# Chunked memory updates, top-two expert mixture, convolutions and a gated recurrence

A Trainium2 kernel in raw Bass, and a series of changes to it. Each change is traced through the code, then its result is given.

The kernel keeps tokens in SBUF and runs one instruction stream per engine, the streams ordered against each other by named semaphores. A memory loop of 16 steps updates the state `P` and `M`: the tensor engine forms products in the eight PSUM banks of `bk`, the vector and scalar engines work on them, and `gpsimd` makes the decayed copies and prefetches the next step. Expert layers and convolutions follow, with norms whose square roots come from the scalar engine. A recurrence of 256 steps closes the kernel: its states go into the ring `hring` of 32 slots, `gpsimd` saves each half of 16 slots into `hist`, and `h_new` and `h_saved` order the writes against the saves. The tensor engine then transposes `hist` and the vector engine adds it to `xs`.

## The inputs

The reference program's inputs, by name, type and shape:

~~~text
x: float32 [4, 16, 16, 64]
L0_conv_Wq: float32 [64, 64]
L0_conv_Wk: float32 [64, 64]
L0_conv_Wv: float32 [64, 64]
L0_conv_w_lr: float32 [64]
L0_conv_w_forget: float32 [64]
L0_conv_w_eta: float32 [64]
L0_conv_w1_0: float32 [64, 128]
L0_conv_w2_0: float32 [128, 64]
L0_conv_w1_1: float32 [64, 128]
L0_conv_w2_1: float32 [128, 64]
L0_ffn_Wr: float32 [64, 8]
L0_ffn_br: float32 [8]
L0_ffn_ln_g: float32 [8, 64]
L0_ffn_ln_b: float32 [8, 64]
L0_ffn_W1: float32 [8, 64, 256]
L0_ffn_b1: float32 [8, 256]
L0_ffn_W2: float32 [8, 256, 64]
L0_ffn_b2: float32 [8, 64]
L1_conv_w1: float32 [1, 1, 64, 16]
L1_conv_b1: float32 [1, 1, 1, 16]
L1_conv_w2: float32 [3, 3, 64, 16]
L1_conv_b2: float32 [1, 1, 1, 16]
L1_conv_w3: float32 [1, 1, 64, 1]
L1_conv_b3: float32 [1, 1, 1, 1]
L1_ffn_U_i: float32 [64, 64]
L1_ffn_V_i: float32 [64, 64]
L1_ffn_b_i: float32 [64]
L1_ffn_U_f: float32 [64, 64]
L1_ffn_V_f: float32 [64, 64]
L1_ffn_b_f: float32 [64]
L1_ffn_U_c: float32 [64, 64]
L1_ffn_V_c: float32 [64, 64]
L1_ffn_b_c: float32 [64]
L1_ffn_U_o: float32 [64, 64]
L1_ffn_V_o: float32 [64, 64]
L1_ffn_b_o: float32 [64]
~~~

## The kernel

This version passes the check below. Parts that the changes do not touch are left out, as marked.

~~~python
from contextlib import ExitStack
import concourse.bass as bass
from concourse import mybir
import numpy as np
F32 = mybir.dt.float32
ALU = mybir.AluOpType
ACT = mybir.ActivationFunctionType
AX = mybir.AxisListType.X
B, T, C, D = 4, 16, 16, 64
DE = 128
NTOK = B * T * C
NT = NTOK // 128
E, H, HC = 8, 256, 2
W = 16
S = W * W
PADW = W + 2
KAPPA = 0.044715
RT2PI = float(np.sqrt(2.0 / np.pi))
LSTM_UN = 32
MEM_UN = 4
TP = T + MEM_UN
def wide(ap, n):
    return bass.AP(ap.tensor, ap.offset, [*ap.ap, [0, n]])
def mid(ap, n):
    return bass.AP(ap.tensor, ap.offset, [ap.ap[0], [0, n], *ap.ap[1:]])
def build(nc, i_, out):
    with ExitStack() as ctx:
        def sb(name, shape):
            return ctx.enter_context(nc.sbuf_tensor(name, shape, F32))
        names = {}
        def sem(name):
            if name not in names:
                names[name] = ctx.enter_context(nc.semaphore(name))
            return names[name]
        bk = ctx.enter_context(nc.psum_tensor("bk", [128, 8, 512], F32))
        ident = sb("ident", [128, 128])
        wqkv = sb("wqkv", [D, 3 * D])
# ... lines 38 to 62 left out
        st = sb("st", [128, NT])
        rs = sb("rs", [128, NT])
        sd = sb("sd", [128, NT])
        nt = sb("nt", [128, 2 * NT])
        qkv2 = sb("qkv2", [128, NT, 2])
        xnT = sb("xnT", [D, NTOK])
        gS = sb("gS", [3, NTOK])
# ... lines 70 to 73 left out
        qksq = sb("qksq", [128, NT, 2 * D])
        qkr = sb("qkr", [128, NT, 2])
        KK = sb("KK", [128, NT, 2 * D])
        QV = sb("QV", [128, NT, 2 * D])
# ... lines 78 to 84 left out
        mem = sb("mem", [128, 5 * B * 2 * DE])
        def part(base, n, k):
            return mem[:, base:base + n * k].rearrange("p (n k) -> p n k", n=n)
        WB = B * 2 * DE
        P = part(0, B, 2 * DE)
        M = part(WB, B, 2 * DE)
        Me = part(2 * WB, B, 2 * DE)
        Pf = part(3 * WB, B, 2 * DE)
        Q = part(4 * WB, B, 2 * DE)
# ... lines 94 to 113 left out
        FW = sb("FW", [128, 2 * DE])
# ... lines 115 to 117 left out
        XT = KK
        x2A = sb("x2A", [D + 1, NTOK])
        t1T = sb("t1T", [128, NTOK])
        L = sb("L", [128, NT, E])
# ... lines 122 to 137 left out
        c1b = sb("c1b", [D + 1, D + 1])
        xcT = x2A
        img = [sb(f"img{n}", [128, PADW, PADW]) for n in range(2)]
        zim = [sb(f"zim{n}", [128, PADW, PADW]) for n in range(2)]
        rz = [sb(f"rz{n}", [128, S]) for n in range(2)]
        sc0 = sb("sc0", [128, NT, D])
        A3 = part(3 * WB, NT, D)
        prod = part(3 * WB + NT * D, NT, D)
        sc1 = part(4 * WB, NT, D)
        t3T = part(0, S + 2 * LSTM_UN, B)[0:D + 1]
        hring = sb("hring", [D + 1, LSTM_UN, B])
        hist = part((S + 2 * LSTM_UN) * B, S + LSTM_UN, B)[0:D]
        lvh = sb("lvh", [D + 1, 3, D])
        gp = sb("gp", [D, B, 3])
        og = sb("og", [D, B])
        cs = [sb(f"cs{n}", [D, B, 3]) for n in range(2)]
        warm = sb("warm", [1, 2])
        def inner(t):
            return t[:, 1:1 + W, 1:1 + W]
        block = ctx.enter_context(nc.Block())
        @block.sync
        def _(sp):
            sp.dma_start(xs[:, :, :], i_["x"]).then_inc(sem("ld_x"), 16)
            for dst, key, s in ((ident[:, :], "ident", "ld_id"), (wqkv[:, :], "wqkv", "ld_a"), (wgate[:, :], "wgate", "ld_a"),
                                (gaff[:, :], "gaff", "ld_g"), (gsel[:, :, :], "gsel", "ld_g"), (memw[:, :], "memw", "ld_m"),
                                (lng[:, :], "lng", "ld_w1"), (lnb[:, :], "lnb", "ld_w1"), (w1[:, :, :], "w1", "ld_w1"),
                                (w2[:, :, :, :], "w2", "ld_w2"), (b2[:, :], "b2", "ld_w2"),
                                (wr[D:128, :], "wr", "ld_r"), (br[:, :], "br", "ld_r"), (notfirst[:, :], "notfirst", "ld_r"),
                                (c1p[:, :, :], "c1p", "ld_c1"), (c1last[:, :], "c1last", "ld_c1"),
                                (w3[:, :], "w3", "ld_3"), (b3[:, :], "b3", "ld_3"), (cb2[:, :], "cb2", "ld_3"),
                                (lu[:, :, :], "lu", "ld_l"), (lv[:, :, :], "lv", "ld_l"),
                                (cw[:, :, :, :], "cw", "ld_cw")):
                sp.dma_start(dst, i_[key]).then_inc(sem(s), 16)
            sp.wait_ge(sem("x_done"), 1)
            sp.dma_start(out, xs[:, :, :]).then_inc(sem("stored"), 16)
            sp.wait_ge(sem("stored"), 16)
        @block.gpsimd
        def _(pool):
            for t in (*kcur, g1T, h1T, dT, dh1T, da1T):
                nc.gpsimd.memset(t[:, :, :], 0.0)
            nc.gpsimd.memset(M[:, :, :], 0.0)
            nc.gpsimd.memset(gates[:, :, :, :], 0.0)
            nc.gpsimd.memset(lrtok[:, :], 0.0)
            nc.gpsimd.memset(kk[:, :, S:], 0.0)
            nc.gpsimd.memset(vT[:, :, S:], 0.0)
            nc.gpsimd.memset(sc0[:, :, :], 0.0)
            nc.gpsimd.memset(gp[:, :, :], 0.0)
            for t in (*img, *zim):
                nc.gpsimd.memset(t[:, :, :], 0.0)
            nc.gpsimd.memset(warm[:, :], 0.0).then_inc(sem("cleared"), 1)
            def prefetch(t, n):
                nc.gpsimd.tensor_copy(kcur[n][:, :, 0:C], kview(kk, t))
                nc.gpsimd.tensor_copy(vcur[n][:, :, :], kview(vT, t))
                nc.gpsimd.tensor_copy(gcur[n][:, :, :], gates[:, :, :, bass.ds(t, 1)].rearrange("p g b o -> p g (b o)"))
                nc.gpsimd.tensor_copy(lrcur[n][:, :], lrtok[:, bass.ds(t, 1)]).then_inc(sem("pre"), 1)
            def kview(tile, t, lo=0):
                return tile[lo:128, :, bass.ds(t * C, C)]
            pool.wait_ge(sem("cleared"), 1)
            pool.wait_ge(sem("ld_w1"), 48)
            nc.gpsimd.tensor_tensor(w1g[0:D, :, :], w1[0:D, :, :], wide(lng[:, :], H), ALU.mult).then_inc(sem("w1g"), 1)
            pool.wait_ge(sem("gates"), 5)
            pool.wait_ge(sem("kkT"), 4)
            prefetch(0, 0)
            with nc.gpsimd.Fori(0, T, MEM_UN) as i:
                for u in range(MEM_UN):
                    t = i + u
                    n = u % 2
                    pool.wait_ge(sem("pre"), t + 1)
                    pool.wait_ge(sem("m_new"), t + 1)
                    nc.gpsimd.tensor_tensor(Me[:, :, :], M[:, :, :], wide(gcur[n][:, 0, :], 2 * DE), ALU.mult)
                    nc.gpsimd.tensor_tensor(Pf[:, :, :], P[:, :, :], wide(gcur[n][:, 1, :], 2 * DE),
                                            ALU.mult).then_inc(sem("decayed"), 1)
                    prefetch(t + 1, 1 - n)
            HU = LSTM_UN // 2
            nc.gpsimd.memset(hring[:, :, :], 0.0).then_inc(sem("h_saved"), HU)
            with nc.gpsimd.Fori(0, S, LSTM_UN) as i:
                for u in (0, HU):
                    pool.wait_ge(sem("h_new"), i + (u + HU + 1))
                    nc.gpsimd.tensor_copy(hist[:, bass.ds(i + u, HU), :], hring[0:D, u:u + HU, :]).then_inc(sem("h_saved"), HU)
        @block.tensor
        def _(pe):
            up = ident[64:128, 64:128]
            pe.wait_ge(sem("ld_id"), 16)
            pe.wait_ge(sem("ln"), 1)
            for n in range(NT):
                ins = nc.tensor.transpose(bk[0:D, n // 4, (n % 4) * 128:(n % 4 + 1) * 128], xn[:, n, :], ident[:, :])
                if n % 4 == 3:
                    ins.then_inc(sem("xnT_ps"), 1)
            pe.wait_ge(sem("ld_a"), 32)
            pe.wait_ge(sem("xnT"), 2)
            for n in range(2):
                nc.tensor.matmul(bk[0:3, 2 + n, :], wgate[:, :], xnT[:, n * 512:(n + 1) * 512], start=True,
                                 stop=True).then_inc(sem("glog"), 1)
            for n in range(NT):
                ins = nc.tensor.matmul(bk[:, 4 + n // 2, (n % 2) * 192:(n % 2 + 1) * 192],
                                       xnT[:, n * 128:(n + 1) * 128], wqkv[:, :], start=True, stop=True)
                if n % 2 == 1:
                    ins.then_inc(sem("qkv_ps"), 1)
            pe.wait_ge(sem("KK"), 1)
            for n in range(NT):
                ins = nc.tensor.transpose(bk[:, n // 4, (n % 4) * 128:(n % 4 + 1) * 128], KK[:, n, :], ident[:, :])
            ins.then_inc(sem("kkT_ps"), 1)
            pe.wait_ge(sem("QV"), 2)
            for n in range(NT):
                ins = nc.tensor.transpose(bk[:, 4 + n // 4, (n % 4) * 128:(n % 4 + 1) * 128], QV[:, n, :], ident[:, :])
            ins.then_inc(sem("qvT_ps"), 1)
            pe.wait_ge(sem("ld_g"), 32)
            pe.wait_ge(sem("glin"), 1)
            for g in range(3):
                ins = nc.tensor.matmul(bk[:, 2, g * B * T:(g + 1) * B * T], gsel[:, g, :], glin[:, :], start=True, stop=True)
            ins.then_inc(sem("gate_ps"), 1)
            pe.wait_ge(sem("ps_clear"), 1)
            with nc.tensor.Fori(0, T, MEM_UN) as i:
                for u in range(MEM_UN):
                    t1 = i + (u + 1)
                    kc = kcur[u % 2]
                    pe.wait_ge(sem("pre"), t1)
                    pe.wait_ge(sem("p1_new"), t1)
                    for b in range(B):
                        ins = nc.tensor.matmul(bk[:, 0, b * C:(b + 1) * C], P[0:D, b, 0:DE], kc[0:D, b, 0:C],
                                               start=True, stop=True)
                    ins.then_inc(sem("a0T"), 1)
                    for b in range(B):
                        ins = nc.tensor.matmul(bk[32 * b:32 * b + C, 1, 0:DE], kc[0:D, b, 0:C], P[0:D, b, 0:DE],
                                               start=True, stop=True)
                    ins.then_inc(sem("a0tok"), 1)
                    nc.tensor.transpose(bk[:, 3, 128:128 + D], kc[0:D, :, :].rearrange("p b c -> p (b c)"),
                                        ident[0:D, 0:D]).then_inc(sem("ktok_ps"), 1)
                    pe.wait_ge(sem("ld_id"), 16)
                    pe.wait_ge(sem("m_new"), t1)
                    for b in range(B):
                        ins = nc.tensor.transpose(bk[0:D, 4, b * DE:(b + 1) * DE], P[:, b, DE + D:2 * DE], ident[:, :])
                    ins.then_inc(sem("w21T_ps"), 1)
                    pe.wait_ge(sem("g0T"), t1)
# ... lines 272 to 295 left out
                    pe.wait_ge(sem("w21T"), t1)
                    pe.wait_ge(sem("dT"), t1)
                    for b in range(B):
                        ins = nc.tensor.matmul(bk[:, 2, 128 + b * C:128 + (b + 1) * C], w21T[64:128, b, :],
                                               dT[64:128, b, 0:C], start=True, stop=True)
                    ins.then_inc(sem("dg1_ps"), 1)
                    pe.wait_ge(sem("ld_id"), 16)
                    pe.wait_ge(sem("g0tok"), t1)
                    pe.wait_ge(sem("a0y"), t1)
                    nc.tensor.transpose(bk[:, 1, 128:128 + D], dT[64:128, :, :].rearrange("p b c -> p (b c)"),
                                        up).then_inc(sem("dtok_ps"), 1)
                    pe.wait_ge(sem("w11T"), t1)
                    pe.wait_ge(sem("da1T"), t1)
                    for b in range(B):
                        ins = nc.tensor.matmul(bk[64:128, 2, 192 + b * C:192 + (b + 1) * C], w11T[:, b, :],
                                               da1T[:, b, 0:C], start=True, stop=True)
                    ins.then_inc(sem("dh1_ps"), 1)
                    pe.wait_ge(sem("dtok"), t1)
                    nc.tensor.transpose(bk[:, 1, 192:192 + DE], da1T[:, :, :].rearrange("p b c -> p (b c)"),
                                        ident[:, :]).then_inc(sem("da1tok_ps"), 1)
                    pe.wait_ge(sem("ld_id"), 16)
                    pe.wait_ge(sem("w20T"), t1)
                    pe.wait_ge(sem("dh1T"), t1)
                    for b in range(B):
                        ins = nc.tensor.matmul(bk[32 * b:32 * b + C, 2, 256:256 + DE], dh1T[64:128, b, 0:C],
                                               w20T[64:128, b, :], start=True, stop=True)
                    ins.then_inc(sem("dg0_ps"), 1)
                    pe.wait_ge(sem("ld_id"), 16)
                    pe.wait_ge(sem("da1tok"), t1)
                    nc.tensor.transpose(bk[:, 1, 320:320 + D], dh1T[64:128, :, :].rearrange("p b c -> p (b c)"),
                                        up).then_inc(sem("dh1tok_ps"), 1)
                    pe.wait_ge(sem("hgtok"), t1)
                    for b in range(B):
                        r = slice(32 * b, 32 * b + C)
                        nc.tensor.matmul(bk[:, 4 + b, 192:256], hgtok[r, D:D + DE], dtok[r, :], start=True, stop=True)
# ... lines 331 to 389 left out
            pe.wait_ge(sem("ld_w2"), 32)
            def up_proj(hf):
                for e in range(E):
                    for c in range(HC):
                        k = hf * E * HC + e * HC + c
                        if k >= 4:
                            pe.wait_ge(sem("hT"), k - 3)
                        nc.tensor.matmul(bk[:, 4 + k % 4, :], w1g[:, e, c * 128:(c + 1) * 128],
                                         x2A[:, hf * 512:(hf + 1) * 512], start=True, stop=True).then_inc(sem("hid_ps"), 1)
            def down_proj(hf):
                pe.wait_ge(sem("hT"), (hf + 1) * E * HC)
                for j in range(4):
                    n = hf * 4 + j
                    if n >= 2:
                        pe.wait_ge(sem("yw"), n - 1)
                    for e in range(E):
                        for c in range(HC):
                            ins = nc.tensor.matmul(bk[:, 2 + n % 2, e * D:(e + 1) * D], hT[:, e, c, j * 128:(j + 1) * 128],
                                                   w2[:, e, c, :], start=(c == 0), stop=(c == HC - 1))
                    ins.then_inc(sem("y_ps"), 1)
# ... lines 410 to 428 left out
            for g in range(2):
# ... lines 430 to 432 left out
                ins.then_inc(sem("c1out"), 1)
            def taps(bank, kind, src, first, last):
                for k in range(9):
                    ins = nc.tensor.matmul(bk[:, bank, 0:S], cw[:, kind, k, :], src[:, k // 3:k // 3 + W, k % 3:k % 3 + W],
                                           start=(first and k == 0), stop=(last and k == 8), skip_group_check=True)
                return ins
# ... lines 439 to 450 left out
                pe.wait_ge(sem("rz"), g + 1)
                for c in range(2):
                    ins = nc.tensor.transpose(bk[:, 2 + g, c * 128:(c + 1) * 128], rz[g][:, c * 128:(c + 1) * 128], ident[:, :])
                ins.then_inc(sem("A3_ps"), 1)
            pe.wait_ge(sem("ln"), 3)
            for n in range(NT):
                ins = nc.tensor.transpose(bk[0:D, 4 + n // 4, (n % 4) * 128:(n % 4 + 1) * 128], xn[:, n, :], ident[:, :])
                if n % 4 == 3:
                    ins.then_inc(sem("t3T_ps"), 1)
            pe.wait_ge(sem("ld_l"), 32)
            pe.wait_ge(sem("t3T"), 3)
            HU = LSTM_UN // 2
            def inputs_part(par, t):
                for g in range(3):
                    nc.tensor.matmul(bk[0:D, 3 * par + g, 0:HU * B], lu[:, g, :], t3T[:, bass.ds(t, HU), :] if not isinstance(t, int)
                                     else t3T[:, t:t + HU, :], start=True, stop=False, skip_group_check=True)
            inputs_part(0, 0)
            pe.wait_ge(sem("h_saved"), HU)
            with nc.tensor.Fori(0, S, LSTM_UN) as i:
                for u in range(LSTM_UN):
                    pe.wait_ge(sem("h_new"), i + (u + 1))
                    for g in range(3):
                        nc.tensor.matmul(bk[0:D, 3 * (u // HU) + g, (u % HU) * B:(u % HU + 1) * B], lvh[:, g, :],
                                         hring[:, (u - 1) % LSTM_UN, :], start=False, stop=True,
                                         skip_group_check=True).then_inc(sem(f"gate{g}_ps"), 1)
                    if u == 1:
                        inputs_part(1, i + HU)
                    if u == HU + 1:
                        inputs_part(0, i + 2 * HU)
            pe.wait_ge(sem("h_saved"), S + HU)
            for n in range(NT):
                b, c = n // 2, n % 2
                ins = nc.tensor.transpose(bk[:, 7, n * D:(n + 1) * D], hist[:, c * 128:(c + 1) * 128, b], ident[0:D, 0:D])
            ins.then_inc(sem("hs_ps"), 1)
        @block.scalar
        def _(act):
            def table(f):
                nc.scalar.activation(warm[:, 0:1], warm[:, 1:2], f)
            def root(n):
                act.wait_ge(sem("var"), n)
                nc.scalar.activation(sd[:, :], rs[:, :], ACT.Sqrt).then_inc(sem("std"), 1)
            act.wait_ge(sem("cleared"), 1)
            table(ACT.Sqrt)
            root(1)
            for n in range(2):
                act.wait_ge(sem("xnT_ps"), n + 1)
                nc.scalar.copy(xnT[:, n * 512:(n + 1) * 512], bk[0:D, n, :]).then_inc(sem("xnT"), 1)
            act.wait_ge(sem("qkv_ps"), 4)
            qkv = bk[:, 4:8, 0:384].rearrange("p k (n c) -> p k n c", n=2)
            nc.scalar.activation(qksq[:, :, :].rearrange("p (k n) c -> p k n c", n=2), qkv[:, :, :, 0:2 * D],
                                 ACT.Square).then_inc(sem("qksq"), 1)
            nc.scalar.copy(QV[:, :, D:2 * D].rearrange("p (k n) c -> p k n c", n=2), qkv[:, :, :, 2 * D:3 * D]).then_inc(sem("QV"), 1)
            act.wait_ge(sem("qk_sq"), 1)
            nc.scalar.activation(qkr[:, :, :], qkv2[:, :, :], ACT.Sqrt).then_inc(sem("qk_n"), 1)
            table(ACT.Gelu_apprx_tanh)
            for n in range(2):
                act.wait_ge(sem("glog"), n + 1)
                nc.scalar.activation(gS[:, n * 512:(n + 1) * 512], bk[0:3, 2 + n, :], ACT.Tanh, scale=0.5).then_inc(sem("gS"), 1)
            act.wait_ge(sem("kkT_ps"), 1)
            for n in range(2):
                nc.scalar.copy(kk[:, 2 * n:2 * n + 2, 0:S], bk[:, n, :].rearrange("p (b s) -> p b s", b=2)).then_inc(sem("kkT"), 1)
            act.wait_ge(sem("qvT_ps"), 1)
            for n in range(2):
                nc.scalar.copy(vT[:, 2 * n:2 * n + 2, 0:S], bk[:, 4 + n, :].rearrange("p (b s) -> p b s", b=2)).then_inc(sem("kkT"), 1)
            for n in range(2):
                nc.scalar.copy(qq[0:D, n * 512:(n + 1) * 512], bk[0:D, 4 + n, :])
                nc.scalar.copy(qq[64:128, n * 512:(n + 1) * 512], bk[0:D, 4 + n, :]).then_inc(sem("qq"), 1)
            with nc.scalar.Fori(0, T, MEM_UN) as i:
                for u in range(MEM_UN):
                    t1 = i + (u + 1)
                    lr = lrcur[u % 2][:, 0:1]
# ... lines 522 to 529 left out
                    act.wait_ge(sem("a0u"), t1)
                    nc.scalar.activation(a0t[:, :], a0u[:, :], ACT.Tanh, scale=RT2PI * KAPPA).then_inc(sem("a0t"), 1)
                    act.wait_ge(sem("w21T_ps"), t1)
                    nc.scalar.mul(w21T[64:128, :, :].rearrange("p b e -> p (b e)"), bk[0:D, 4, :], 0.5).then_inc(sem("w21T"), 1)
# ... lines 534 to 541 left out
                    act.wait_ge(sem("a1u"), t1)
                    nc.scalar.activation(a1t[:, :], a1u[:, :], ACT.Tanh, scale=RT2PI * KAPPA).then_inc(sem("a1t"), 1)
                    act.wait_ge(sem("a1t"), t1)
                    nc.scalar.activation(a1s[:, :], a1t[:, :], ACT.Square).then_inc(sem("a1tq"), 1)
# ... lines 546 to 564 left out
            for n in range(2):
                act.wait_ge(sem("f_a1"), n + 1)
                nc.scalar.activation(g1F[:, n * 512:(n + 1) * 512], bk[:, 6 + n, :], ACT.Gelu_apprx_tanh).then_inc(sem("f_g1"), 1)
            table(ACT.Sqrt)
            root(2)
            root(3)
            table(ACT.Gelu)
            for n in range(2):
                act.wait_ge(sem("XT_ps"), n + 1)
                nc.scalar.copy(t1T[64:128, n * 512:(n + 1) * 512], bk[64:128, 2 + n, :]).then_inc(sem("t1T"), 1)
                nc.scalar.copy(x2A[0:D, n * 512:(n + 1) * 512], bk[0:D, 2 + n, :]).then_inc(sem("x2A"), 1)
            def gelus(hf):
                if hf == 1:
                    act.wait_ge(sem("y_ps"), 4)
                for k in range(hf * E * HC, (hf + 1) * E * HC):
                    e, c = k % (E * HC) // HC, k % HC
                    act.wait_ge(sem("hid_ps"), k + 1)
                    nc.scalar.activation(hT[:, e, c, :], bk[:, 4 + k % 4, :], ACT.Gelu).then_inc(sem("hT"), 1)
            act.wait_ge(sem("md"), 1)
            nc.scalar.activation(p1[:, :], md[:, :], ACT.Tanh, scale=0.5).then_inc(sem("p12"), 1)
            gelus(0)
            act.wait_ge(sem("W8T_ps"), 1)
            for n in range(2):
                nc.scalar.copy(W8T[:, n * 512:(n + 1) * 512], bk[0:E, n, :]).then_inc(sem("W8T"), 1)
            gelus(1)
            table(ACT.Sqrt)
            root(4)
            for n in range(2):
                act.wait_ge(sem("xcT_ps"), n + 1)
                nc.scalar.copy(xcT[0:D, n * 512:(n + 1) * 512], bk[0:D, 4 + n, :]).then_inc(sem("xcT"), 1)
            for g in range(2):
                act.wait_ge(sem("c1out"), g + 1)
                nc.scalar.activation(inner(img[g]), bk[:, 2 + g, 0:S].rearrange("p (y x) -> p y x", x=W), ACT.Relu).then_inc(sem("img"), 1)
            act.wait_ge(sem("ld_3"), 48)
            act.wait_ge(sem("z"), 2)
            nc.scalar.activation(rz[0][:, :], bk[:, 0, 0:S], ACT.Relu, bias=cb2[:, 0:1]).then_inc(sem("rz"), 1)
            act.wait_ge(sem("z_ps"), 4)
            nc.scalar.activation(rz[1][:, :], bk[:, 1, 0:S], ACT.Relu, bias=cb2[:, 0:1]).then_inc(sem("rz"), 1)
            root(5)
            table(ACT.Tanh)
            act.wait_ge(sem("rec_init"), 1)
            HU = LSTM_UN // 2
            with nc.scalar.Fori(0, S, LSTM_UN) as i:
                for u in range(LSTM_UN):
                    t1 = i + (u + 1)
                    cols = slice((u % HU) * B, (u % HU + 1) * B)
                    bank = 3 * (u // HU)
                    act.wait_ge(sem("gate0_ps"), t1)
                    nc.scalar.activation(gp[:, :, 0:2], wide(bk[0:D, bank, cols], 2), ACT.Tanh)
                    act.wait_ge(sem("gate1_ps"), t1)
                    nc.scalar.activation(bk[0:D, 6, 1:3 * B:3], bk[0:D, bank + 1, cols], ACT.Tanh, scale=0.5).then_inc(sem("in_gate"), 1)
                    act.wait_ge(sem("gate2_ps"), t1)
                    nc.scalar.activation(og[:, :], bk[0:D, bank + 2, cols], ACT.Tanh, scale=0.5)
                    act.wait_ge(sem("c_new"), t1)
                    nc.scalar.activation(bk[0:D, 6, 16:16 + B], cs[u % 2][:, :, 2], ACT.Tanh, scale=0.5).then_inc(sem("tanh_c"), 1)
        @block.vector
        def _(dve):
            links, norms = [0], [0]
            def link(ins):
                links[0] += 1
                ins.then_inc(sem("dve"), 1)
                dve.wait_ge(sem("dve"), links[0])
            def newton(y, v, tmp):
                link(nc.vector.tensor_tensor(tmp, y, y, ALU.mult))
                link(nc.vector.scalar_tensor_tensor(tmp, tmp, -0.5, v, ALU.mult, ALU.mult))
                link(nc.vector.scalar_tensor_tensor(y, tmp, 1.5, y, ALU.add, ALU.mult))
            def norm(src, dst, eps, signal):
                link(nc.vector.tensor_reduce(st[:, :], src, AX, ALU.add))
                link(nc.vector.tensor_scalar(st[:, :], st[:, :], -1.0 / D, None, ALU.mult))
                link(nc.vector.tensor_tensor(xc[:, :, :], src, wide(st[:, :], D), ALU.add))
                link(nc.vector.tensor_tensor(xq[:, :, :], xc[:, :, :], xc[:, :, :], ALU.mult))
                link(nc.vector.tensor_reduce(rs[:, :], xq[:, :, :], AX, ALU.add))
                nc.vector.tensor_scalar(rs[:, :], rs[:, :], 1.0 / D, eps, ALU.mult, ALU.add).then_inc(sem("var"), 1)
                norms[0] += 1
                dve.wait_ge(sem("std"), norms[0])
                link(nc.vector.reciprocal(sd[:, :], sd[:, :]))
                newton(sd[:, :], rs[:, :], nt[:, 0:NT])
                ins = nc.vector.tensor_tensor(dst, xc[:, :, :], wide(sd[:, :], D), ALU.mult)
                if signal:
                    ins.then_inc(sem(signal), 1)
# ... lines 645 to 648 left out
            dve.wait_ge(sem("qksq"), 1)
            link(nc.vector.tensor_reduce(qkr[:, :, :], qksq[:, :, :].rearrange("p n (a c) -> p n a c", a=2), AX, ALU.add))
            nc.vector.tensor_scalar(qkv2[:, :, :], qkr[:, :, :], 1e-24, None, ALU.max).then_inc(sem("qk_sq"), 1)
            dve.wait_ge(sem("qk_n"), 1)
            link(nc.vector.reciprocal(qkr[:, :, :], qkr[:, :, :]))
            newton(qkr[:, :, :], qkv2[:, :, :], nt[:, :].rearrange("p (n a) -> p n a", a=2))
            qkv = bk[:, 4:8, 0:384].rearrange("p k (n c) -> p k n c", n=2)
            def unit(dst, a):
                return nc.vector.tensor_tensor(dst.rearrange("p (k n) c -> p k n c", n=2), qkv[:, :, :, a * D:(a + 1) * D],
                                               wide(qkr[:, :, a].rearrange("p (k n) -> p k n", n=2), D), ALU.mult)
            unit(KK[:, :, 0:D], 1)
            unit(KK[:, :, D:2 * D], 1).then_inc(sem("KK"), 1)
# ... lines 661 to 664 left out
            nc.vector.tensor_scalar(glin[:, :], gsum[:, :], gaff[:, 0:1], gaff[:, 1:2], ALU.mult, ALU.add).then_inc(sem("glin"), 1)
            dve.wait_ge(sem("cleared"), 1)
            dve.wait_ge(sem("gate_ps"), 1)
            nc.vector.tensor_copy(gates[:, :, :, 0:T], bk[:, 2, 0:3 * B * T].rearrange("p (g b t) -> p g b t", g=3, b=B)).then_inc(sem("gates"), 1)
# ... lines 669 to 741 left out
            link(nc.vector.tensor_tensor(L[:, :, :], bk[:, 0, 0:NT * E].rearrange("p (n e) -> p n e", n=NT), mid(br[:, :], NT), ALU.add))
            def first_max(src, m, pick):
                link(nc.vector.tensor_reduce(m[:, :], src[:, :, :], AX, ALU.max))
                link(nc.vector.tensor_tensor(eq[:, :, :], src[:, :, :], wide(m[:, :], E), ALU.is_equal))
                flat = "p n e -> p (n e)"
                link(nc.vector.tensor_tensor_scan(cum[:, :, :].rearrange(flat), notfirst[:, :], eq[:, :, :].rearrange(flat),
                                                  0.0, ALU.mult, ALU.add))
                link(nc.vector.scalar_tensor_tensor(pick[:, :, :], cum[:, :, :], 1.0, eq[:, :, :], ALU.is_equal, ALU.mult))
# ... lines 750 to 758 left out
            nc.vector.tensor_tensor(W8[:, :, :], pick1[:, :, :], pick2[:, :, :], ALU.add).then_inc(sem("W8"), 1)
            def combine(hf):
                for j in range(4):
                    n = hf * 4 + j
                    dve.wait_ge(sem("y_ps"), n + 1)
                    nc.vector.tensor_tensor(yw[n % 2][:, :, :], bk[:, 2 + n % 2, :].rearrange("p (e d) -> p e d", e=E),
                                            wide(W8[:, n, :], D), ALU.mult).then_inc(sem("yw"), 1)
                    dve.wait_ge(sem("yw"), n + 1)
                    nc.vector.tensor_reduce(ysum[:, n, :], yw[n % 2][:, :, :].rearrange("p e d -> p d e"), AX, ALU.add).then_inc(sem("ysum"), 1)
# ... lines 768 to 774 left out
            norm(xs[:, :, :], xn[:, :, :], 1e-6, "ln")
            for k, (need, bank) in enumerate(((1, 0), (2, 0), (3, 1))):
                dve.wait_ge(sem("z_ps"), need)
                nc.vector.tensor_scalar(inner(zim[bank]), bk[:, bank, 0:S].rearrange("p (y x) -> p y x", x=W), cb2[:, 0:1], None,
                                        ALU.add).then_inc(sem("z"), 1)
            for g in range(2):
# ... lines 781 to 799 left out
                        t3T[0:D, c * 128:(c + 1) * 128, 2 * n:2 * n + 2].rearrange("p s b -> p b s"),
                        bk[0:D, 4 + n, :].rearrange("p (b c s) -> p b c s", b=2, c=2)[:, :, c, :])
                ins.then_inc(sem("t3T"), 1)
            nc.vector.memset(t3T[D:D + 1, :, :], 1.0).then_inc(sem("t3T"), 1)
            dve.wait_ge(sem("ld_l"), 32)
            nc.vector.memset(lvh[D:D + 1, :, :], 0.0)
            nc.vector.tensor_scalar(lvh[0:D, :, :], lv[:, :, :], 0.5, None, ALU.mult)
            link(nc.vector.memset(bk[0:D, 6, 0:32], 0.0))
            nc.vector.memset(bk[0:D, 6, 2:3 * B:3], 1.0).then_inc(sem("rec_init"), 1)
            nc.vector.memset(og[:, :], 0.0).then_inc(sem("h_new"), 1)
            HU = LSTM_UN // 2
            flat3 = "p b k -> p (b k)"
            with nc.vector.Fori(0, S, LSTM_UN) as i:
                for u in range(LSTM_UN):
                    t1 = i + (u + 1)
                    c_t = cs[u % 2]
                    if u % HU == 0:
                        dve.wait_ge(sem("h_saved"), i + u)
                    dve.wait_ge(sem("in_gate"), t1)
                    nc.vector.tensor_tensor_scan(c_t[:, :, :].rearrange(flat3), bk[0:D, 6, 0:3 * B], gp[:, :, :].rearrange(flat3),
                                                 0.0, ALU.mult, ALU.add).then_inc(sem("c_new"), 1)
                    dve.wait_ge(sem("tanh_c"), t1)
                    nc.vector.scalar_tensor_tensor(hring[0:D, u, :], og[:, :], 1.0, bk[0:D, 6, 16:16 + B],
                                                   ALU.add, ALU.mult).then_inc(sem("h_new"), 1)
                    dve.wait_ge(sem("h_new"), i + (u + 2))
                    nc.vector.scalar_tensor_tensor(gp[:, :, 2], hring[0:D, u, :], 0.5, c_t[:, :, 2], ALU.mult, ALU.mult).then_inc(sem("hc"), 1)
                    dve.wait_ge(sem("hc"), t1)
            dve.wait_ge(sem("hs_ps"), 1)
            nc.vector.scalar_tensor_tensor(xs[:, :, :], bk[:, 7, :].rearrange("p (n d) -> p n d", n=NT), 0.5, xs[:, :, :],
                                           ALU.mult, ALU.add).then_inc(sem("x_done"), 1)
def layouts(a):
    f = np.float32
    x = np.asarray(a["x"], f)
    o = {"x": np.ascontiguousarray(x.reshape(NT, 128, D).transpose(1, 0, 2))}
    o["ident"] = np.eye(128, dtype=f)
# ... lines 835 to 873 left out
    o["cb2"] = np.tile(np.asarray(a["L1_conv_b2"]).reshape(16), 8)[:, None]
# ... lines 875 to 879 left out
def kernel(**inputs):
# ... lines 881 to 884 left out
    for name, v in layouts(inputs).items():
        arrays[f"in_{name}"] = v
        aps[name] = nc.dram_tensor(f"in_{name}", v.shape, mybir.dt.from_np(v.dtype), kind="ExternalInput").ap()
    out = nc.dram_tensor("out", (128, NT, D), F32, kind="ExternalOutput").ap()
# ... lines 889 to 893 left out
~~~

## The check

Each version is built for the chip and then run in the instruction-level simulator with its race detector on. The run must end, and the outputs must be finite and agree with the reference within bounds. A version can fail by a data race (a PSUM bank conflict among them), a semaphore race, a deadlock, NaN or inf, wrong values, a read of memory that it has not written, or a refusal by the build. The simulator fills memory that was never written with NaN and refuses most reads of bytes that still belong to an earlier tile.

## Change 1, to the kernel above

~~~diff
--- before.py
+++ after.py
@@ -209,7 +209,7 @@
                                             ALU.mult).then_inc(sem("decayed"), 1)
                     prefetch(t + 1, 1 - n)
             HU = LSTM_UN // 2
-            nc.gpsimd.memset(hring[:, :, :], 0.0).then_inc(sem("h_saved"), HU)
+            nc.gpsimd.memset(hring[:, :, :], 0.0).then_inc(sem("h_saved"), HU + 1)
             with nc.gpsimd.Fori(0, S, LSTM_UN) as i:
                 for u in (0, HU):
                     pool.wait_ge(sem("h_new"), i + (u + HU + 1))
~~~

The increment of `h_saved` attached to the `gpsimd` memset of `hring` becomes `HU + 1` in place of `HU`, and every wait on the semaphore stays as it was. Two things are to be checked: whether each wait on `h_saved` can still be met only after the save of `hring` that it stands for, and whether the vector engine's first write of `hring` comes after the memset.

Completion of the memset takes `h_saved` from 0 to 17, and each `gpsimd` copy into `hist` adds `HU` = 16, so k copies leave 17 + 16k. At step s = 16m, `dve.wait_ge(sem("h_saved"), i + u)` asks for 16m. The half to be overwritten was last filled by steps s - 32 to s - 17, which copy m - 1 saves. That copy leaves 16m + 1; copy m - 2 leaves 16m - 15, which is too low. The tensor engine's `HU` = 16 is met by the memset alone, since the first copy waits for `h_new` at 17. Its `S + HU` = 272 lies above the 257 of 15 copies and below the 273 of 16.

At step 0 the vector engine asks for 0. Its write of `hring[0:D, u, :]` stands behind `tanh_c` at 1. The scalar engine posts that after waiting for `gate0_ps`, `gate1_ps` and `gate2_ps`, whose matmuls follow `pe.wait_ge(sem("h_saved"), HU)`. The write therefore comes after the memset, and every wait still stands for the same save.

Verdict: it passes the check.

Result: the version passed the check.

## Change 2, on top of change 1

~~~diff
--- before.py
+++ after.py
@@ -17,6 +17,8 @@
 KAPPA = 0.044715
 RT2PI = float(np.sqrt(2.0 / np.pi))
 LSTM_UN = 32
+FILL, FILL_N = 4, 512
+MFILL = 9
 MEM_UN = 4
 TP = T + MEM_UN
 def wide(ap, n):
@@ -152,6 +154,7 @@
         og = sb("og", [D, B])
         cs = [sb(f"cs{n}", [D, B, 3]) for n in range(2)]
         warm = sb("warm", [1, 2])
+        idle = ctx.enter_context(nc.sbuf_tensor("idle", [128, 128 + FILL_N], mybir.dt.bfloat16))
         def inner(t):
             return t[:, 1:1 + W, 1:1 + W]
         block = ctx.enter_context(nc.Block())
@@ -176,6 +179,7 @@
             for t in (*kcur, g1T, h1T, dT, dh1T, da1T):
                 nc.gpsimd.memset(t[:, :, :], 0.0)
             nc.gpsimd.memset(M[:, :, :], 0.0)
+            nc.gpsimd.memset(idle[:, :], 0.0)
             nc.gpsimd.memset(gates[:, :, :, :], 0.0)
             nc.gpsimd.memset(lrtok[:, :], 0.0)
             nc.gpsimd.memset(kk[:, :, S:], 0.0)
@@ -217,6 +221,10 @@
         @block.tensor
         def _(pe):
             up = ident[64:128, 64:128]
+            def keep_busy(count, bank):
+                for _ in range(count):
+                    nc.tensor.matmul(bk[:, bank, 0:FILL_N], idle[:, 0:128], idle[:, 128:128 + FILL_N], start=True, stop=True)
+            pe.wait_ge(sem("cleared"), 1)
             pe.wait_ge(sem("ld_id"), 16)
             pe.wait_ge(sem("ln"), 1)
             for n in range(NT):
@@ -251,6 +259,7 @@
                 for u in range(MEM_UN):
                     t1 = i + (u + 1)
                     kc = kcur[u % 2]
+                    keep_busy(MFILL, 7)
                     pe.wait_ge(sem("pre"), t1)
                     pe.wait_ge(sem("p1_new"), t1)
                     for b in range(B):
@@ -465,9 +474,10 @@
                     nc.tensor.matmul(bk[0:D, 3 * par + g, 0:HU * B], lu[:, g, :], t3T[:, bass.ds(t, HU), :] if not isinstance(t, int)
                                      else t3T[:, t:t + HU, :], start=True, stop=False, skip_group_check=True)
             inputs_part(0, 0)
-            pe.wait_ge(sem("h_saved"), HU)
+            pe.wait_ge(sem("h_saved"), HU + 1)
             with nc.tensor.Fori(0, S, LSTM_UN) as i:
                 for u in range(LSTM_UN):
+                    keep_busy(FILL, 7)
                     pe.wait_ge(sem("h_new"), i + (u + 1))
                     for g in range(3):
                         nc.tensor.matmul(bk[0:D, 3 * (u // HU) + g, (u % HU) * B:(u % HU + 1) * B], lvh[:, g, :],
@@ -477,7 +487,7 @@
                         inputs_part(1, i + HU)
                     if u == HU + 1:
                         inputs_part(0, i + 2 * HU)
-            pe.wait_ge(sem("h_saved"), S + HU)
+            pe.wait_ge(sem("h_saved"), S + HU + 1)
             for n in range(NT):
                 b, c = n // 2, n % 2
                 ins = nc.tensor.transpose(bk[:, 7, n * D:(n + 1) * D], hist[:, c * 128:(c + 1) * 128, b], ident[0:D, 0:D])
@@ -814,7 +824,7 @@
                     t1 = i + (u + 1)
                     c_t = cs[u % 2]
                     if u % HU == 0:
-                        dve.wait_ge(sem("h_saved"), i + u)
+                        dve.wait_ge(sem("h_saved"), i + (u + 1))
                     dve.wait_ge(sem("in_gate"), t1)
                     nc.vector.tensor_tensor_scan(c_t[:, :, :].rearrange(flat3), bk[0:D, 6, 0:3 * B], gp[:, :, :].rearrange(flat3),
                                                  0.0, ALU.mult, ALU.add).then_inc(sem("c_new"), 1)
~~~

The tensor engine gets filler matmuls on a zeroed `idle` tensor, written to bank 7 of `bk` in both loops, and the waits on `h_saved` rise by one. Two things are to be checked: whether each wait on `h_saved` matches a count reached after the save it needs, and whether bank 7 holds nothing still to be read when `keep_busy(MFILL, 7)` overwrites it.

`h_saved` is 17 after the memset of `hring` and 17 + 16k after k copies. Step s = 16m asks for 16m + 1, the count of copy m - 1, which saved the half now overwritten. The tensor engine's 17 is the memset, and its 273 is all 16 copies. These waits match.

Bank 7 receives a step's products for b = 3, because `nc.tensor.matmul(bk[:, 4 + b, 192:256], ...)` fills banks 4 to 7. Only the vector and scalar engines can read them out for the new state. The tensor engine learns that this state is ready at `pe.wait_ge(sem("p1_new"), t1)` and `pe.wait_ge(sem("m_new"), t1)`.

`keep_busy(MFILL, 7)` stands above both lines and carries no wait. From the second step on, nine matmuls write all 512 columns of bank 7 on 128 partitions while the previous step's products may still be unread. The Trainium skill, "PSUM — Partial Sum Buffer", says that two engines in one bank and quadrant collide even on disjoint columns. The read and the fillers have no order: a data race.

Verdict: it fails with a data race.

Result: the version failed with a data race.

~~~text
PsumBankConflict: PSUM bank conflict (core 0): DVE READ(bk) and the earlier PE WRITE(bk) both use PSUM bank 7, partitions 0-31, and nothing orders them: the earlier instruction is PE instruction #121 and engine DVE is only synchronized with PE instructions through #112. Two engines may not access one 2048-byte PSUM bank within the same 32-partition quadrant at the same time, reads included and whether or not their bytes overlap (here partitions 0-127 on PE and 0-127 on DVE): the bank is one single-ported RAM per partition and the hardware does not arbitrate. On trn2 the NEFF runs to completion and NRT reports TRAINIUM_NC_ERROR_TYPE_PSUM_COLLISION (NRT_EXEC_COMPLETED_WITH_ERR, code 1004), a colliding read can return corrupted data and a colliding Activation or DVE write is mostly dropped; measured for every pairing of a PE write, an Activation read or write and a DVE read or write in one block, clean across quadrants and across banks. Order the two with a semaphore wait, or put them on different banks. (neuron-cc's scheduler fences such pairs, in a pass concourse does not run; Tile serializes the accesses to each PSUM bank.)
[cut]
~~~

## Change 3, to the kernel above

~~~diff
--- before.py
+++ after.py
@@ -814,7 +814,7 @@
                     t1 = i + (u + 1)
                     c_t = cs[u % 2]
                     if u % HU == 0:
-                        dve.wait_ge(sem("h_saved"), i + u)
+                        dve.wait_ge(sem("h_saved"), i + (u + 1))
                     dve.wait_ge(sem("in_gate"), t1)
                     nc.vector.tensor_tensor_scan(c_t[:, :, :].rearrange(flat3), bk[0:D, 6, 0:3 * B], gp[:, :, :].rearrange(flat3),
                                                  0.0, ALU.mult, ALU.add).then_inc(sem("c_new"), 1)
~~~

In the recurrence, the vector engine's wait on `h_saved` at each half of the ring asks for `i + (u + 1)` in place of `i + u`. Two things are to be checked: whether the save that lifts `h_saved` to the new count depends only on `h_new` increments issued before the wait, and whether the last half's count is within what `gpsimd` has posted by then.

The memset of `hring` adds 16 to `h_saved` and each copy into `hist` adds 16, so k copies leave 16 + 16k. Step s = 16m now asks for 16m + 1: k = m - 1 misses it by one and k = m meets it. Copy m waits in `pool.wait_ge(sem("h_new"), i + (u + HU + 1))` with i + u = s - 16, so for s + 1. The memset of `og` brings `h_new` to 1 and each step adds 1, so steps 0 to s - 1 bring it to s + 1. All those increments belong to instructions ahead of the wait on the vector queue, and copy m needs nothing from step s.

The last half starts at s = 240 and asks for 241. Fourteen copies leave 240 and fifteen leave 256. The fifteenth saves steps 224 to 239 and needs `h_new` at 241, which is 1 + 240. Step 0 asks for 1, which the memset's 16 meets. Copy m comes after copy m - 1, which saved the slots about to be overwritten, so the ring stays protected and no wait looks ahead.

Verdict: it passes the check.

Result: the version passed the check.

## Change 4, on top of change 3

~~~diff
--- before.py
+++ after.py
@@ -209,7 +209,7 @@
                                             ALU.mult).then_inc(sem("decayed"), 1)
                     prefetch(t + 1, 1 - n)
             HU = LSTM_UN // 2
-            nc.gpsimd.memset(hring[:, :, :], 0.0).then_inc(sem("h_saved"), HU)
+            nc.gpsimd.memset(hring[:, :, :], 0.0).then_inc(sem("h_saved"), HU + 1)
             with nc.gpsimd.Fori(0, S, LSTM_UN) as i:
                 for u in (0, HU):
                     pool.wait_ge(sem("h_new"), i + (u + HU + 1))
@@ -465,7 +465,7 @@
                     nc.tensor.matmul(bk[0:D, 3 * par + g, 0:HU * B], lu[:, g, :], t3T[:, bass.ds(t, HU), :] if not isinstance(t, int)
                                      else t3T[:, t:t + HU, :], start=True, stop=False, skip_group_check=True)
             inputs_part(0, 0)
-            pe.wait_ge(sem("h_saved"), HU)
+            pe.wait_ge(sem("h_saved"), HU + 1)
             with nc.tensor.Fori(0, S, LSTM_UN) as i:
                 for u in range(LSTM_UN):
                     pe.wait_ge(sem("h_new"), i + (u + 1))
@@ -477,7 +477,7 @@
                         inputs_part(1, i + HU)
                     if u == HU + 1:
                         inputs_part(0, i + 2 * HU)
-            pe.wait_ge(sem("h_saved"), S + HU)
+            pe.wait_ge(sem("h_saved"), S + HU + 1)
             for n in range(NT):
                 b, c = n // 2, n % 2
                 ins = nc.tensor.transpose(bk[:, 7, n * D:(n + 1) * D], hist[:, c * 128:(c + 1) * 128, b], ident[0:D, 0:D])
~~~

The memset of `hring` now adds `HU + 1` to `h_saved`, and the tensor engine's two waits on it, before and after the recurrence, rise by one. Two things are to be checked: whether the total of `h_saved` reaches `S + HU + 1` only with the last copy into `hist`, and whether the vector engine's waits for `i + (u + 1)` still protect each half of `hring`.

`h_saved` collects 17 from the memset and 16 from each of the `S` / `HU` = 16 copies: 17 + 256 = 273, which is `S + HU + 1`. With any one copy missing the sum is at most 257, so 273 implies that all 256 positions of `hist` that the transposes read are written. The sixteenth copy waits for `h_new` at 240 + 17 = 257, the memset of `og` plus 256 steps, so the count is reached. The wait ahead of the recurrence asks for 17, which the memset gives alone; the first copy comes only with `h_new` at 17.

The vector engine asks for 16m + 1 at step s = 16m. With 17 + 16k after k copies, k = m - 1 meets it exactly and k = m - 2 is 16 short. Copy m - 1 saves steps s - 32 to s - 17, which last filled the slots now to be written. It needs `h_new` at s - 15, and step s - 17 posts that count before the wait. Steps 0 and 16 ask for 1 and 17, and both are met by the memset. Each half stays protected, and no wait depends on a later step.

Verdict: it passes the check.

Result: the version passed the check.

## Change 5, on top of change 4

~~~diff
--- before.py
+++ after.py
@@ -814,7 +814,7 @@
                     t1 = i + (u + 1)
                     c_t = cs[u % 2]
                     if u % HU == 0:
-                        dve.wait_ge(sem("h_saved"), i + (u + 1))
+                        dve.wait_ge(sem("h_saved"), i + u)
                     dve.wait_ge(sem("in_gate"), t1)
                     nc.vector.tensor_tensor_scan(c_t[:, :, :].rearrange(flat3), bk[0:D, 6, 0:3 * B], gp[:, :, :].rearrange(flat3),
                                                  0.0, ALU.mult, ALU.add).then_inc(sem("c_new"), 1)
~~~

The vector engine's wait on `h_saved` in the recurrence goes back to `i + u`, while the memset of `hring` keeps its increment of `HU + 1`. Two things are to be checked: whether a count of `i + u` is reached only after the half of `hring` about to be overwritten has been copied, and whether the first step, which waits for zero, is ordered after the memset.

After k copies into `hist`, `h_saved` is 17 + 16k. Step s = 16m now asks for 16m. Copy m - 1 leaves 16m + 1 and meets the wait; copy m - 2 leaves 16m - 15 and does not. Because the counts move in jumps of 16, asking for 16m in place of 16m + 1 picks the same copy. Copy m - 1 saves steps s - 32 to s - 17, and those are the steps that filled the slots which steps s to s + 15 overwrite.

At s = 0 the wait asks for 0 and passes at once. The step's scan writes `cs`; its first write of the ring is `hring[0:D, u, :]`, placed behind `dve.wait_ge(sem("tanh_c"), t1)` with t1 = 1. The scalar engine posts `tanh_c` after waiting for all three gate semaphores at 1. The tensor engine posts those from matmuls issued after `pe.wait_ge(sem("h_saved"), HU + 1)`, and only the memset's 17 meets that wait before any copy. The memset is complete before the vector engine writes the ring.

Verdict: it passes the check.

Result: the version passed the check.

## Change 6, on top of change 4

~~~diff
--- before.py
+++ after.py
@@ -17,6 +17,8 @@
 KAPPA = 0.044715
 RT2PI = float(np.sqrt(2.0 / np.pi))
 LSTM_UN = 32
+FILL, FILL_N = 4, 512
+MFILL = 3
 MEM_UN = 4
 TP = T + MEM_UN
 def wide(ap, n):
@@ -152,6 +154,7 @@
         og = sb("og", [D, B])
         cs = [sb(f"cs{n}", [D, B, 3]) for n in range(2)]
         warm = sb("warm", [1, 2])
+        idle = ctx.enter_context(nc.sbuf_tensor("idle", [128, 128 + FILL_N], mybir.dt.bfloat16))
         def inner(t):
             return t[:, 1:1 + W, 1:1 + W]
         block = ctx.enter_context(nc.Block())
@@ -176,6 +179,7 @@
             for t in (*kcur, g1T, h1T, dT, dh1T, da1T):
                 nc.gpsimd.memset(t[:, :, :], 0.0)
             nc.gpsimd.memset(M[:, :, :], 0.0)
+            nc.gpsimd.memset(idle[:, :], 0.0)
             nc.gpsimd.memset(gates[:, :, :, :], 0.0)
             nc.gpsimd.memset(lrtok[:, :], 0.0)
             nc.gpsimd.memset(kk[:, :, S:], 0.0)
@@ -217,6 +221,10 @@
         @block.tensor
         def _(pe):
             up = ident[64:128, 64:128]
+            def keep_busy(count, bank):
+                for _ in range(count):
+                    nc.tensor.matmul(bk[:, bank, 0:FILL_N], idle[:, 0:128], idle[:, 128:128 + FILL_N], start=True, stop=True)
+            pe.wait_ge(sem("cleared"), 1)
             pe.wait_ge(sem("ld_id"), 16)
             pe.wait_ge(sem("ln"), 1)
             for n in range(NT):
@@ -251,6 +259,7 @@
                 for u in range(MEM_UN):
                     t1 = i + (u + 1)
                     kc = kcur[u % 2]
+                    keep_busy(MFILL, 7)
                     pe.wait_ge(sem("pre"), t1)
                     pe.wait_ge(sem("p1_new"), t1)
                     for b in range(B):
@@ -468,6 +477,7 @@
             pe.wait_ge(sem("h_saved"), HU + 1)
             with nc.tensor.Fori(0, S, LSTM_UN) as i:
                 for u in range(LSTM_UN):
+                    keep_busy(FILL, 7)
                     pe.wait_ge(sem("h_new"), i + (u + 1))
                     for g in range(3):
                         nc.tensor.matmul(bk[0:D, 3 * (u // HU) + g, (u % HU) * B:(u % HU + 1) * B], lvh[:, g, :],
~~~

Filler matmuls on a zeroed bfloat16 tensor `idle` are added to both tensor-engine loops, three per memory step and four per recurrence step, all into bank 7 of `bk`. Two things are to be checked: whether every read of bank 7 from the previous memory step is over before `keep_busy(MFILL, 7)` writes it, and whether `cleared` covers the memset of `idle`.

In step t = 0, `nc.tensor.matmul(bk[:, 4 + b, 192:256], ...)` puts products of `hgtok` and `dtok` into banks 4 to 7, bank 7 for b = 3. Of the engines, only vector and scalar can read PSUM, so one of them must take these products into the new state. The tensor engine hears of that state at `pe.wait_ge(sem("p1_new"), t1)` and `pe.wait_ge(sem("m_new"), t1)`, with t1 = 2 in the second step. `keep_busy(MFILL, 7)` stands above both lines and carries no wait of its own. Its three matmuls write columns 0 to 511 of bank 7 on 128 partitions, and no printed wait holds them until `p1_new` reaches 2.

`nc.gpsimd.memset(idle[:, :], 0.0)` precedes the memset of `warm` that posts `cleared`. Each Q7 core works in order, and an instruction completes when all eight cores have finished, so `pe.wait_ge(sem("cleared"), 1)` covers `idle`.

The fault is in bank 7: the read of step 0's products and the second step's filler writes use the same bank in all four quadrants without any order. That is a data race.

Verdict: it fails with a data race.

Result: the version failed with a data race.

~~~text
PsumBankConflict: PSUM bank conflict (core 0): DVE READ(bk) and the earlier PE WRITE(bk) both use PSUM bank 7, partitions 0-31, and nothing orders them: the earlier instruction is PE instruction #109 and engine DVE is only synchronized with PE instructions through #106. Two engines may not access one 2048-byte PSUM bank within the same 32-partition quadrant at the same time, reads included and whether or not their bytes overlap (here partitions 0-127 on PE and 0-127 on DVE): the bank is one single-ported RAM per partition and the hardware does not arbitrate. On trn2 the NEFF runs to completion and NRT reports TRAINIUM_NC_ERROR_TYPE_PSUM_COLLISION (NRT_EXEC_COMPLETED_WITH_ERR, code 1004), a colliding read can return corrupted data and a colliding Activation or DVE write is mostly dropped; measured for every pairing of a PE write, an Activation read or write and a DVE read or write in one block, clean across quadrants and across banks. Order the two with a semaphore wait, or put them on different banks. (neuron-cc's scheduler fences such pairs, in a pass concourse does not run; Tile serializes the accesses to each PSUM bank.)
[cut]
~~~

## Change 7, on top of change 4

~~~diff
--- before.py
+++ after.py
@@ -465,7 +465,7 @@
                     nc.tensor.matmul(bk[0:D, 3 * par + g, 0:HU * B], lu[:, g, :], t3T[:, bass.ds(t, HU), :] if not isinstance(t, int)
                                      else t3T[:, t:t + HU, :], start=True, stop=False, skip_group_check=True)
             inputs_part(0, 0)
-            pe.wait_ge(sem("h_saved"), HU + 1)
+            pe.wait_ge(sem("h_saved"), HU)
             with nc.tensor.Fori(0, S, LSTM_UN) as i:
                 for u in range(LSTM_UN):
                     pe.wait_ge(sem("h_new"), i + (u + 1))
~~~

The tensor engine's wait on `h_saved` before the recurrence goes back to `HU`, while the memset of `hring` adds `HU + 1`. Two things are to be checked: whether `h_saved` can reach `HU` only once that memset is complete, and whether all rows of `hring[:, LSTM_UN - 1, :]` are written when the first step's matmuls read them.

`h_saved` starts at 0. Its first increment is the memset's 17, posted when the memset completes, and the copies into `hist` stand behind it on the `gpsimd` queue. The first copy also waits for `h_new` at 17: the memset of `og` plus 16 finished steps. Those steps need gate matmuls that come after this very wait of the tensor engine. No copy can therefore contribute before the wait has passed, and the count goes from 0 straight to 17. Asking for 16 and asking for 17 are both met at that one event.

The matmuls at u = 0 read `hring[:, (u - 1) % LSTM_UN, :]`, which is slot 31 with `D + 1` = 65 rows. `nc.gpsimd.memset(hring[:, :, :], 0.0)` writes all 65 rows of all 32 slots, including row 64, while the vector engine's step writes cover only `hring[0:D, u, :]`. With the memset complete, slot 31 is zero in every row, so the first step reads written memory. The later waits keep their counts: 16m + 1 at step 16m, and 273 at the end.

Verdict: it passes the check.

Result: the version passed the check.

## Change 8, on top of change 4

~~~diff
--- before.py
+++ after.py
@@ -477,7 +477,7 @@
                         inputs_part(1, i + HU)
                     if u == HU + 1:
                         inputs_part(0, i + 2 * HU)
-            pe.wait_ge(sem("h_saved"), S + HU + 1)
+            pe.wait_ge(sem("h_saved"), S + HU)
             for n in range(NT):
                 b, c = n // 2, n % 2
                 ins = nc.tensor.transpose(bk[:, 7, n * D:(n + 1) * D], hist[:, c * 128:(c + 1) * 128, b], ident[0:D, 0:D])
~~~

The tensor engine's wait on `h_saved` before the final transposes of `hist` goes back to `S + HU`, while the memset of `hring` adds `HU + 1`. Two things are to be checked: whether `h_saved` stays below `S + HU` until the last copy into `hist` has finished, and whether that last increment implies that all earlier copies into `hist` have landed.

The memset adds 17 to `h_saved` and each copy into `hist` adds 16. The loop of `gpsimd` runs over 256 / 32 = 8 trips of two copies, so there are 16 copies. After 15 of them the count is 17 + 240 = 257, which is 15 below `S + HU` = 272. The sixteenth takes it to 273, and 272 is passed only then. Its own wait, `h_new` at 240 + 17 = 257, is met by the memset of `og` plus all 256 steps, so the increment does come.

Each copy posts its 16 on its own completion, so a count is a sum of finished instructions. With any single copy unfinished the sum is at most 257, and with the memset unfinished at most 256. A count of 272 or more therefore needs all 17 contributions, whatever the order in which they land. The 16 copies cover `hist[:, bass.ds(i + u, HU), :]` for i + u = 0, 16, up to 240, which is every one of the 256 positions that the transposes read. The transposes that follow read only finished data.

Verdict: it passes the check.

Result: the version passed the check.
